# A change to a kernel

A Trainium2 kernel in raw Bass. Each change is traced through the code before it is run; then its result is given, and at the end why.

## The inputs

From the reference program:

~~~python
kernel_name = 'mk_adaln_ffn_d1_seqx_r8_2f0212'
~~~

The reference program's inputs, by name, type and shape:

~~~text
x: float32 [128, 32, 512]
itok_B_78_3631: int32 [128]
L0_cond_log_dt: float32 [32]
L0_cond_C: float32 [32, 64, 2]
L0_cond_log_A_real: float32 [32, 64]
L0_cond_A_imag: float32 [32, 64]
L0_cond_D: float32 [32]
L0_ffn_gate_w: float32 [1376, 512]
L0_ffn_up_w: float32 [1376, 512]
L0_ffn_down_w: float32 [512, 1376]
L0_ffn_gate_w_scale: float32 []
L0_ffn_up_w_scale: float32 []
L0_ffn_down_w_scale: float32 []
L0_ffn_gate_in_scale: float32 []
L0_ffn_up_in_scale: float32 []
L0_ffn_down_in_scale: float32 []
~~~

## The kernel

This version passes the check below. Parts that the changes do not touch are left out, as marked.

~~~python
from contextlib import ExitStack
import math
import numpy as np
import concourse.bass as bass
from concourse import mybir
F32 = mybir.dt.float32
F32R = mybir.dt.float32r
BF16 = mybir.dt.bfloat16
I32 = mybir.dt.int32
ALU = mybir.AluOpType
ACT = mybir.ActivationFunctionType
P = 128
B, C, L = 128, 32, 512
N = 64
I = 1376
HB = 4
NBLK = C // HB
TOK = HB * B
LB = L // P
CH = -(-I // P)
TAIL = I - (CH - 1) * P
# ... lines 22 to 30 stand in the diff
UP20 = 2.0 ** 20
DOWN20 = 2.0 ** -20
FLOOR = 1.5 * 2.0 ** -6
TOP = 448.0 * 2.0 ** -20
MAGIC = 1.5 * 2.0 ** 23
LOG2E = 1.4426950408889634
# ... lines 37 to 42 stand in the diff
def width(c):
    return P if c < CH - 1 else TAIL
def pair_rows(e):
    return (P, 2) if e < PAIRS - 1 else (TAIL, 1)
def adaln_ffn_kernel(nc, xT, xn, length, params, consts, dskip, scales, wg_d, wu_d, wd_d, out):
    kpad = nc.dram_tensor("kpad_scratch", (C, ROW), F32, kind="Internal")
    toep_d = bass.AP(kpad, 0, [[HB * ROW, NBLK], [1, P], [ROW, HB], [1, L]])
    with ExitStack() as ctx:
        def sb(name, shape, dt=F32):
            return ctx.enter_context(nc.sbuf_tensor(name, shape, dt))
        def sem(name):
            return ctx.enter_context(nc.semaphore(name))
        def bank(name):
            return ctx.enter_context(nc.psum_tensor(name, [P, 512], F32))
        gate_ps = [bank(f"gate_ps{i}") for i in range(2)]
        up_ps = [bank(f"up_ps{i}") for i in range(2)]
        down_ps = [bank(f"down_ps{i}") for i in range(2)]
        y_ps = [bank(f"y_ps{i}") for i in range(2)]
# ... lines 61 to 76 stand in the diff
        xres = [sb(f"xres{i}", [P, HB, L]) for i in range(2)]
        ym = [sb(f"ym{i}", [P, L]) for i in range(2)]
        yv = [sb(f"yv{i}", [P, 2, L]) for i in range(2)]
        yc = [sb(f"yc{i}", [P, 2, L]) for i in range(2)]
        yt = [sb(f"yt{i}", [P, 2, L]) for i in range(2)]
        yq = [sb(f"yq{i}", [P, 2, LB, TOK], BF16) for i in range(2)]
        sil = [sb(f"sil{i}", [P, TOK]) for i in range(2)]
        hv = [sb(f"hv{i}", [P, 2, TOK]) for i in range(2)]
# ... lines 85 to 114 stand in the diff
        y_ready, ym_done, yscaled = sem("y_ready"), sem("ym_done"), sem("yscaled")
        yt_done, yr_done, yq_ready = sem("yt_done"), sem("yr_done"), sem("yq_ready")
        down_ready, out_done = sem("down_ready"), sem("out_done")
        stored = [sem(f"stored{i}") for i in range(2)]
# ... lines 119 to 136 stand in the diff
                sp.dma_start(xt[par][:], xT[g]).then_inc(xt_in[par], 16)
            def load_toep(g, par):
                sp.dma_start(toep[par][:], toep_d[g]).then_inc(conv_in[par], 16)
            def load_res(g, par):
                sp.dma_start(xres[par][:], xn[:, bass.ts(g, HB), :]).then_inc(xres_in[par], 16)
            def store(g, par):
                sp.dma_start(out[:, bass.ts(g, HB), :], xres[par][:]).then_inc(stored[par], 16)
            load_x_t(0, 0)
# ... lines 145 to 152 stand in the diff
            sp.wait_ge(k_stored[0], 16)
            for h in range(HB):
                sp.dma_start(toep[0][:, h], toep_d[0, :, h]).then_inc(toep_first[h], 16)
            store_k(1)
            store_k(2)
            load_res(0, 0)
            sp.wait_ge(k_stored[1], 16)
            load_toep(1, 1)
            load_res(1, 1)
            def next_conv(g, par):
                at_least(sp, y_ready, HB * (g - 1))
                load_x_t(g, par)
                load_toep(g, par)
            def turn(g, par, half, conv):
                at_least(sp, out_done, EMPTY + HB * (g - 1))
# ... lines 168 to 170 left out
                at_least(sp, stored[par], 16 * (half + 1 - par))
                load_res(g, par)
            sp.wait_ge(k_stored[2], 16)
            next_conv(2, 0)
            next_conv(3, 1)
            with sp.Fori(0, (NBLK - 4) // 2) as j:
                turn(2 * j + 2, 0, j + 1, True)
                turn(2 * j + 3, 1, j + 1, True)
            turn(NBLK - 2, 0, NBLK // 2 - 1, False)
            turn(NBLK - 1, 1, NBLK // 2 - 1, False)
            sp.wait_ge(out_done, EMPTY + HB * (NBLK - 1))
            store(NBLK - 2, 0)
            for t in range(HB):
                sp.wait_ge(out_done, EMPTY + HB * (NBLK - 1) + t + 1)
                sp.dma_start(out[:, HB * (NBLK - 1) + t, :], xres[1][:, t, :]).then_inc(stored[1], 16)
            sp.wait_ge(stored[0], 16 * (NBLK // 2 + 1))
            sp.wait_ge(stored[1], 16 * (NBLK // 2 - 1 + HB))
# ... lines 188 to 253 stand in the diff
                at_least(act, ym_done, m + 1)
                at_least(act, yt_done, m - 1)
                nc.scalar.activation(yv[q][:, 0, :], ym[q][:], ACT.Copy, scale=fac[:, D_GATE:D_GATE + 1])
                nc.scalar.activation(yv[q][:, 1, :], ym[q][:], ACT.Copy, scale=fac[:, D_UP:D_UP + 1])
            def magnitude_y(g, h):
                m = HB * g + h
                q = h % 2
                at_least(act, yr_done, m - 1)
                nc.scalar.activation(yc[q][:, 0, :], ym[q][:], ACT.Abs, scale=fac[:, R_GATE:R_GATE + 1])
                nc.scalar.activation(yc[q][:, 1, :], ym[q][:], ACT.Abs,
                                     scale=fac[:, R_UP:R_UP + 1]).then_inc(yscaled, 1)
            def abs_prod(m, e, n):
# ... lines 266 to 268 left out
                nc.scalar.activation(hc[e % 2][0:w, 0:k], hv[e % 2][0:w, 0:k], ACT.Abs, scale=UP20).then_inc(abs_ready, 1)
            def slots(g, par, first, ahead):
                for c in range(CH):
# ... lines 272 to 276 left out
                    nc.scalar.activation(sil[b][0:w, :], gate_ps[b][0:w, :], ACT.Silu,
                                         scale=fac[0:w, S_GATE:S_GATE + 1]).then_inc(silu_done, 1)
# ... lines 279 to 286 left out
            act.wait_ge(scales_ready, 1)
# ... lines 288 to 291 left out
                if h == 0:
                    for stored_k in k_stored:
                        act.wait_ge(stored_k, 16)
            slots(0, 0, True, 2)
            with act.Fori(0, (NBLK - 4) // 2) as j:
                slots(2 * j + 1, 1, False, 2)
                slots(2 * j + 2, 0, False, 2)
            slots(NBLK - 3, 1, False, 2)
            slots(NBLK - 2, 0, False, 1)
            slots(NBLK - 1, 1, False, 0)
# ... lines 302 to 319 stand in the diff
                    if isinstance(m, int) and m < HB:
                        pe.wait_ge(toep_first[h], 16)
                    elif h == 0:
                        at_least(pe, conv_in[par], 16 * (half + par))
                    if h == 0:
                        at_least(pe, xt_in[par], 16 * (half + 1))
                    at_least(pe, ym_done, m - 1)
                for d in distances:
                    last = nc.tensor.matmul(y_ps[h % 2][:, d * P:L], toep[par][:, h, d * P:(d + 1) * P],
                                            xt[par][:, h, 0:L - d * P], start=(d == 0), stop=(d == 2))
                if d == 2:
                    last.then_inc(y_ready, 1)
            def down_part(g, par, c):
                for s in range(HB * c, HB * (c + 1)):
# ... lines 334 to 339 left out
                    mm = nc.tensor.matmul(down_ps[t % 2][:], hq[par][0:w, k, t * P:(t + 1) * P],
                                          wd[0:w, k, :], start=(k == 0), stop=(k == CH - 1))
                    if k == CH - 1:
                        mm.then_inc(down_ready, 1)
            def by_channel(h):
                pe.wait_ge(yq_ready, h + 1)
                cols = slice(h * B, (h + 1) * B)
                for c in range(2):
                    for ps, wt, version, ready in ((gate_ps, wg, 0, gate_ready), (up_ps, wu, 1, up_ready)):
                        for k in range(LB):
                            mm = nc.tensor.matmul(ps[c][:, cols], wt[:, k, c * P:(c + 1) * P],
                                                  yq[0][:, version, k, cols], start=(k == 0), stop=(k == LB - 1))
                        if h == HB - 1:
                            mm.then_inc(ready, 1)
            def slots(g, par, half, down, ahead):
                for c in range(CH):
# ... lines 356 to 358 left out
                    if not (isinstance(n, int) and n < 2):
                        at_least(pe, silu_done, n - 1)
                        at_least(pe, prod_done, n - 1)
                        for lo, hi in (((0, HB - 1), (HB - 1, HB)) if c == 0 else ((0, HB),)):
                            if c == 0:
                                at_least(pe, yq_ready, HB * g + hi)
                            cols = slice(lo * B, hi * B)
                            for ps, wt, version, ready in ((gate_ps, wg, 0, gate_ready), (up_ps, wu, 1, up_ready)):
                                for k in range(LB):
                                    mm = nc.tensor.matmul(ps[b][0:w, cols], wt[:, k, c * P:c * P + w],
                                                          yq[par][:, version, k, cols], start=(k == 0), stop=(k == LB - 1))
                                if hi == HB:
                                    mm.then_inc(ready, 1)
                    for step, h, distances in CONV_PLAN.get(c, ()):
                        if step <= ahead:
                            conv(g + step, (par + step) % 2, half + (1 if step == 2 else par), h, distances)
# ... lines 375 to 381 stand in the diff
            by_channel(1)
            conv(1, 1, 0, 0, [0, 1, 3, 2])
            by_channel(2)
            by_channel(3)
            conv(1, 1, 0, 1, [0, 1, 3])
            slots(0, 0, 0, False, 2)
            with pe.Fori(0, (NBLK - 4) // 2) as j:
                slots(2 * j + 1, 1, j, True, 2)
                slots(2 * j + 2, 0, j + 1, True, 2)
            slots(NBLK - 3, 1, (NBLK - 3) // 2, True, 2)
            slots(NBLK - 2, 0, (NBLK - 2) // 2, True, 1)
            slots(NBLK - 1, 1, None, True, 0)
            last_banks = [y_ps[0], y_ps[1], down_ps[0], down_ps[1]]
            early = CH - 3
            for t, chunks in ((0, range(early)), (1, range(early)), (0, range(early, CH)), (1, range(early, CH)),
                              (2, range(CH)), (3, range(CH))):
                for k in chunks:
                    w = width(k)
                    if t == 0:
                        pe.wait_ge(hq_ready, PAIRS * (NBLK - 1) + k // 2 + 1)
                    if t >= 2 and k == 0:
                        pe.wait_ge(out_done, EMPTY + HB * (NBLK - 1) + t - 3)
                    mm = nc.tensor.matmul(last_banks[t][:], hq[1][0:w, k, t * P:(t + 1) * P],
                                          wd[0:w, k, :], start=(k == 0), stop=(k == CH - 1))
                    if k == CH - 1:
                        mm.then_inc(down_ready, 1)
        @block.vector
# ... lines 409 to 418 stand in the diff
                link(v.tensor_scalar(x, x, -87.0, 88.0, ALU.max, ALU.min))
                link(v.tensor_scalar(kf, x, LOG2E, MAGIC, ALU.mult, ALU.add))
                link(v.tensor_scalar(kf, kf, MAGIC, None, ALU.subtract))
# ... lines 422 to 505 stand in the diff
                m = HB * g + h
                q = h % 2
                at_least(dve, y_ready, m + 1)
                at_least(dve, yscaled, m - 1)
                v.tensor_tensor(ym[q][:], y_ps[q][:], mask[:].rearrange("p k b -> p (k b)"),
                                ALU.mult).then_inc(ym_done, 1)
            def sum_y(g, h):
                m = HB * g + h
                q = h % 2
                at_least(dve, yscaled, m + 1)
                v.scalar_tensor_tensor(yt[q][:], yc[q][:], FLOOR, yv[q][:], ALU.max, ALU.add).then_inc(yt_done, 1)
            def yq_of(par, h):
                return yq[par][:, :, :, h * B:(h + 1) * B].rearrange("p v k b -> p (v k) b")
            def round_y(g, par, h):
# ... lines 520 to 523 left out
                v.scalar_tensor_tensor(yq_of(par, h), yc[q][:].rearrange("p v (k b) -> p (v k) b", k=LB), FLOOR,
                                       yt[q][:].rearrange("p v (k b) -> p (v k) b", k=LB), ALU.max, ALU.subtract,
# ... lines 526 to 529 left out
            def product(n, m, par, c):
# ... lines 531 to 535 left out
                v.scalar_tensor_tensor(hv[c // 2 % 2][0:w, c % 2], up_ps[b][0:w, :], fac[0:w, S_UP:S_UP + 1],
                                       sil[b][0:w, :], ALU.mult, ALU.mult).then_inc(prod_done, 1)
            def rounded_sum(m, e):
# ... lines 539 to 541 left out
                v.scalar_tensor_tensor(ht[e % 2][0:w, 0:k], hc[e % 2][0:w, 0:k], FLOOR, hv[e % 2][0:w, 0:k],
                                       ALU.max, ALU.add).then_inc(t_done, 1)
            def rounded(m, g, par, e):
                w, k = pair_rows(e)
                at_least(dve, t_done, m + 1)
                if e == 0:
                    at_least(dve, down_ready, READ + HB * (g - 1))
                v.scalar_tensor_tensor(hq[par][0:w, 2 * e:2 * e + k, :], hc[e % 2][0:w, 0:k], FLOOR,
                                       ht[e % 2][0:w, 0:k], ALU.max, ALU.subtract, reverse1=True).then_inc(hr_done, 1)
            def clip(m, par, e):
                w, k = pair_rows(e)
                at_least(dve, hr_done, m + 1)
                part = hq[par][0:w, 2 * e:2 * e + k, :]
                v.tensor_scalar(part, part, TOP, -TOP, ALU.min, ALU.max).then_inc(hq_ready, 1)
            def residual(g, par, half, t, ps=None):
                if t == 0:
                    at_least(dve, xres_in[par], 16 * (half + 1))
                at_least(dve, down_ready, READ + HB * g + t + 1)
                v.scalar_tensor_tensor(xres[par][:, t, :], (ps or down_ps[t % 2])[:], f(S_DOWN), xres[par][:, t, :],
                                       ALU.mult, ALU.add).then_inc(out_done, 1)
# ... lines 562 to 588 left out
                    if ahead and c in CLIP_PLAN:
                        clip_y(g + 1, 1 - par, CLIP_PLAN[c])
            mask_y(0, 0)
            mask_y(0, 1)
            for h in range(HB):
                sum_y(0, h)
                if h + 2 < HB:
                    mask_y(0, h + 2)
                round_y(0, 0, h)
# ... lines 598 to 603 stand in the diff
                slots(2 * j + 2, 0, j, False, 2)
            slots(NBLK - 3, 1, NBLK // 2 - 2, False, 2)
            slots(NBLK - 2, 0, NBLK // 2 - 2, False, 1)
            slots(NBLK - 1, 1, NBLK // 2 - 1, False, 0)
            last = PAIRS * NBLK - 1
            rounded(last - 1, NBLK - 1, 1, PAIRS - 2)
            rounded_sum(last, PAIRS - 1)
            clip(last - 1, 1, PAIRS - 2)
            rounded(last, NBLK - 1, 1, PAIRS - 1)
            clip(last, 1, PAIRS - 1)
            for t in range(HB):
                residual(NBLK - 1, 1, NBLK // 2 - 1, t, (y_ps[0], y_ps[1], down_ps[0], down_ps[1])[t])
CONV_PLAN = {
    7: [(2, 0, [0])], 8: [(2, 0, [1, 3])], 9: [(2, 0, [2]), (2, 1, [0])], 10: [(2, 1, [1, 3])],
    0: [(1, 1, [2])], 1: [(1, 2, [0])], 2: [(1, 2, [1, 3])], 3: [(1, 2, [2]), (1, 3, [0])],
    4: [(1, 3, [1, 3])], 5: [(1, 3, [2])],
}
MASK_PLAN = {9: (2, 0), 0: (1, 1), 3: (1, 2), 5: (1, 3)}
SCALE_PLAN = {0: (1, 0), 1: (1, 1), 4: (1, 2), 6: (1, 3)}
MAGNITUDE_PLAN = {1: (1, 0), 2: (1, 1), 5: (1, 2), 7: (1, 3)}
SUM_PLAN = {2: 0, 3: 1, 6: 2, 8: 3}
ROUND_PLAN = {3: 0, 4: 1, 7: 2, 9: 3}
# ... lines 626 to 641 stand in the diff
    from concourse.bass_utils import run_bass_kernel_spmd
    a = {k: np.asarray(v) for k, v in inputs.items()}
# ... lines 644 to 661 stand in the diff
    arrays = {k: np.ascontiguousarray(z) for k, z in arrays.items()}
    args = [nc.dram_tensor(k, z.shape, mybir.dt.from_np(z.dtype), kind="ExternalInput").ap() for k, z in arrays.items()]
    args.append(nc.dram_tensor("out", (B, C, L), F32, kind="ExternalOutput").ap())
    adaln_ffn_kernel(nc, *args)
    r = run_bass_kernel_spmd(nc, [arrays], core_ids=[0])
    return r.results[0]["out"]
~~~

## The check

Each version is built for the chip and then run in the instruction-level simulator with its race detector on. The run must end, and the outputs must be finite and agree with the reference within bounds. A version can fail by a data race, a semaphore race, a deadlock, NaN or inf, wrong values, a read of memory that it has not written, or a refusal by the build. The simulator fills memory that was never written with NaN and refuses most reads of bytes that still belong to an earlier tile.

## Change 1, to the kernel above

~~~diff
--- before.py
+++ after.py
@@ -22,9 +22,11 @@
 PAIRS = (CH + 1) // 2
 KA, KB = 16, 32
 M = KB + KA
+JC = C // 2
+FIRST = 2
 PADK = P - 1
 ROW = 640
-K_GROUPS = [range(0, 4), range(4, 16), range(16, 32)]
+K_GROUPS = [slice(0, FIRST), slice(FIRST, 6), slice(6, JC)]
 WARM = 14
 READ = 1
 EMPTY = 2
@@ -37,6 +39,7 @@
 LN2_HI = 0.693145751953125
 LN2_LO = 0.6931471805599453 - LN2_HI
 INV_2PI = 1.0 / (2 * math.pi)
+TURN = 6.283185
 PI2_1 = 6.28125
 PI2_2 = 2 * math.pi - PI2_1
 PI_IN = 3.1415925
@@ -61,16 +64,16 @@
         wg = sb("wg", [P, LB, I], BF16)
         wu = sb("wu", [P, LB, I], BF16)
         wd = sb("wd", [P, CH, L], BF16)
-        prm = sb("prm", [P, 5 * C])
-        cst = sb("cst", [P, M + 5 + LB])
+        prm = sb("prm", [P, 5 * JC])
+        cst = sb("cst", [P, M + 1 + LB + KA])
         scl = sb("scl", [P, 6])
-        dsk = sb("dsk", [1, C])
+        dsk = sb("dsk", [P, JC, KB])
         leni = sb("leni", [P, B], I32)
         lenf = sb("lenf", [P, B])
         mask = sb("mask", [P, LB, B])
         fac = sb("fac", [P, 10])
         R_GATE, R_UP, S_GATE, S_UP, S_DOWN, R_DOWN, T_UP, D_GATE, D_UP = range(9)
-        sm = sb("sm", [P, 40, C])
+        sm = sb("sm", [P, 40, JC])
         zrow = sb("zrow", [C, P])
         toep = [sb(f"toep{i}", [P, HB, L]) for i in range(2)]
         xt = [sb(f"xt{i}", [P, HB, L]) for i in range(2)]
@@ -85,30 +88,34 @@
         hc = [sb(f"hc{i}", [P, 2, TOK]) for i in range(2)]
         ht = [sb(f"ht{i}", [P, 2, TOK]) for i in range(2)]
         hq = [sb(f"hq{i}", [P, CH, TOK], BF16) for i in range(2)]
-        def inside(tile, lo, n):
+        def inside(tile, lo, *shape):
             flat = tile[:].rearrange("p a b -> p (a b)")
             flat = flat if flat.dtype == F32 else flat.bitcast(F32)
-            return flat[:, C * lo:C * (lo + n)].rearrange("p (c m) -> p c m", m=n)
-        ang, g1 = inside(xres[0], 0, M), inside(xres[0], M, KA)
-        turns, g2 = inside(xres[1], 0, M), inside(xres[1], M, KA)
-        dec, e2 = inside(hq[0], 0, M), inside(hq[0], M, KB)
-        esin, gcos, gsin = inside(hq[1], 0, KB), inside(hq[1], KB, KA), inside(hq[1], KB + KA, KA)
-        krow = inside(hc[0], 0, KB)[0:KA]
+            flat = flat[:, lo:lo + math.prod(shape)]
+            if len(shape) == 3:
+                return flat.rearrange("p (j t m) -> p j t m", t=shape[1], m=shape[2])
+            return flat.rearrange("p (j m) -> p j m", m=shape[1])
+        turns, whole = inside(xres[0], 0, JC, M), inside(xres[0], JC * M, JC, M)
+        wave = inside(xres[1], 0, JC, 2, M)
+        dec = inside(hq[0], 0, JC, M)
+        gu, gv = inside(hq[1], 0, JC, 2, KA), inside(hq[1], 2 * JC * KA, JC, 2, KA)
+        gk = inside(hq[1], 4 * JC * KA, JC, 2, KA)
+        krow = inside(hc[0], 0, C, KB)[0:KA]
+        parts = [slice(0, FIRST), slice(FIRST, JC)]
+        halves = [slice(0, N), slice(N, P)]
         params_in, consts_in, scales_in = sem("params_in"), sem("consts_in"), sem("scales_in")
-        weights_in = sem("weights_in")
+        gate_in, weights_in = sem("gate_in"), sem("weights_in")
         xt_in = [sem(f"xt_in{i}") for i in range(2)]
         conv_in = [sem(f"conv_in{i}") for i in range(2)]
         xres_in = [sem(f"xres_in{i}") for i in range(2)]
         chain = sem("chain")
         zeros_set, k_stored = sem("zeros_set"), [sem(f"k_stored{i}") for i in range(len(K_GROUPS))]
         toep_first = [sem(f"toep_first{h}") for h in range(HB)]
-        parts_ready, decay_ready, gabs_ready = sem("parts_ready"), sem("decay_ready"), sem("gabs_ready")
-        small_ang_ready, small_sin_ready = sem("small_ang_ready"), sem("small_sin_ready")
-        ang_ready, sin_ready = sem("ang_ready"), sem("sin_ready")
-        dec_arg_ready, dec_ready, norm_ready = sem("dec_arg_ready"), sem("dec_ready"), sem("norm_ready")
-        pool_chain = sem("pool_chain")
-        e2_ready, g_ready, scales_ready = sem("e2_ready"), sem("g_ready"), sem("scales_ready")
-        k_ready, skip_added, k_copied = sem("k_ready"), sem("skip_added"), sem("k_copied")
+        dec_arg_ready, dec_ready = sem("dec_arg_ready"), sem("dec_ready")
+        angle_ready, sines_ready = sem("angle_ready"), sem("sines_ready")
+        turns_ready, abs_turns_ready, wave_ready = sem("turns_ready"), sem("abs_turns_ready"), sem("wave_ready")
+        g_ready, scales_ready, fac_ready = sem("g_ready"), sem("scales_ready"), sem("fac_ready")
+        k_ready, k_copied = sem("k_ready"), sem("k_copied")
         gate_ready, up_ready, silu_done = sem("gate_ready"), sem("up_ready"), sem("silu_done")
         prod_done, abs_ready = sem("prod_done"), sem("abs_ready")
         t_done, hr_done, hq_ready = sem("t_done"), sem("hr_done"), sem("hq_ready")
@@ -119,18 +126,21 @@
         def at_least(eng, s, v):
             if not (isinstance(v, int) and v <= 0):
                 eng.wait_ge(s, v)
-        def k_in_bank(i):
-            hs = K_GROUPS[i]
-            bank = (down_ps[0], down_ps[1], y_ps[1])[i]
-            return (bank[0:KA, 0:len(hs) * KB].rearrange("p (h b) -> p h b", b=KB), slice(hs[0], hs[-1] + 1))
+        def k_in_bank(i, half):
+            js = K_GROUPS[i]
+            bank = (down_ps, gate_ps, up_ps)[i][half]
+            return bank[0:KA, 0:(js.stop - js.start) * KB].rearrange("p (j b) -> p j b", b=KB)
+        def rows_of_k(i, half):
+            return krow[:].rearrange("p (j f) b -> p j f b", f=2)[:, K_GROUPS[i], half]
         block = ctx.enter_context(nc.Block())
         @block.sync
         def _(sp):
             sp.dma_start(prm[:], params).then_inc(params_in, 16)
             sp.dma_start(cst[:], consts).then_inc(consts_in, 16)
+            sp.dma_start(dsk[0:1], dskip[0:1]).then_inc(consts_in, 16)
+            sp.dma_start(dsk[N:N + 1], dskip[1:2]).then_inc(consts_in, 16)
             sp.dma_start(scl[:], scales.partition_broadcast(P)).then_inc(scales_in, 16)
             sp.dma_start(leni[:], length.partition_broadcast(P)).then_inc(scales_in, 16)
-            sp.dma_start(dsk[:], dskip).then_inc(scales_in, 16)
             sp.wait_ge(zeros_set, 1)
             sp.dma_start(bass.AP(kpad, 0, [[ROW, C], [1, PADK]]), zrow[:, 0:PADK]).then_inc(stored[0], 16)
             def load_x_t(g, par):
@@ -145,8 +155,8 @@
             load_x_t(1, 1)
             sp.wait_ge(stored[0], 16)
             def store_k(b):
-                lo, n = K_GROUPS[b][0], len(K_GROUPS[b])
-                sp.wait_ge(k_copied, b + 1)
+                lo, n = 2 * K_GROUPS[b].start, 2 * (K_GROUPS[b].stop - K_GROUPS[b].start)
+                sp.wait_ge(k_copied, 2 * (b + 1))
                 sp.dma_start(bass.AP(kpad, lo * ROW + PADK, [[KB, KA], [ROW, n], [1, KB]]),
                              krow[:, lo:lo + n, :]).then_inc(k_stored[b], 16)
             store_k(0)
@@ -188,66 +198,32 @@
         @block.gpsimd
         def _(pool):
             nc.gpsimd.memset(zrow[:], 0.0).then_inc(zeros_set, 1)
-            pool.dma_start(wg[:], wg_d).then_inc(weights_in, 16)
+            pool.dma_start(wg[:], wg_d).then_inc(gate_in, 16)
             pool.dma_start(wu[:], wu_d).then_inc(weights_in, 16)
             pool.dma_start(wd[:, 0:CH - 1, :],
                            wd_d[0:(CH - 1) * P, :].rearrange("(k p) n -> p k n", p=P)).then_inc(weights_in, 16)
             pool.dma_start(wd[0:TAIL, CH - 1, :], wd_d[(CH - 1) * P:I, :]).then_inc(weights_in, 16)
-            count = [0]
-            def link(ins):
-                count[0] += 1
-                ins.then_inc(pool_chain, 1)
-                pool.wait_ge(pool_chain, count[0])
-            gp = nc.gpsimd
-            pool.wait_ge(decay_ready, 1)
-            def s(i):
-                return sm[:, i, :]
-            link(gp.tensor_scalar(s(19), s(14), -87.0, None, ALU.max))
-            link(gp.tensor_scalar(s(20), s(19), LOG2E, MAGIC, ALU.mult, ALU.add))
-            link(gp.tensor_scalar(s(20), s(20), MAGIC, None, ALU.subtract))
-            for ln2 in (LN2_HI, LN2_LO):
-                link(gp.tensor_scalar(s(21), s(20), ln2, None, ALU.mult))
-                link(gp.tensor_tensor(s(19), s(19), s(21), ALU.subtract))
-            link(gp.tensor_scalar(s(22), s(19), 1.0 / math.factorial(7), None, ALU.mult))
-            for d in range(6, 0, -1):
-                link(gp.tensor_scalar(s(22), s(22), 1.0 / math.factorial(d), None, ALU.add))
-                link(gp.tensor_tensor(s(22), s(22), s(19), ALU.mult))
-            link(gp.tensor_scalar(s(23).bitcast(I32), s(20), 127.0, 2.0 ** 23, ALU.add, ALU.mult))
-            link(gp.tensor_tensor(s(22), s(22), s(23), ALU.mult))
-            link(gp.tensor_scalar(s(23), s(23), -1.0, None, ALU.add))
-            link(gp.tensor_tensor(s(24), s(22), s(23), ALU.add))
-            gp.tensor_scalar(s(25), s(24), 1.0, None, ALU.add)
-            cr, ci, ai = (prm[:, i * C:(i + 1) * C] for i in (3, 4, 2))
-            gp.tensor_tensor(s(34), ci, ai, ALU.mult)
-            gp.tensor_tensor(s(35), cr, s(9), ALU.mult)
-            gp.tensor_tensor(s(36), cr, ai, ALU.mult)
-            link(gp.tensor_tensor(s(37), ci, s(9), ALU.mult))
-            gp.tensor_tensor(s(34), s(34), s(35), ALU.subtract)
-            link(gp.tensor_tensor(s(36), s(36), s(37), ALU.add))
-            pool.wait_ge(norm_ready, 1)
-            gp.tensor_tensor(s(34), s(34), s(32), ALU.mult)
-            gp.tensor_tensor(s(36), s(36), s(32), ALU.mult).then_inc(parts_ready, 1)
-            pool.wait_ge(dec_ready, 1)
-            pool.wait_ge(sin_ready, 3)
-            for i in range(2):
-                hs = slice(i * C // 2, (i + 1) * C // 2)
-                gp.tensor_tensor(e2[:, hs], esin[:, hs], dec[:, hs, 0:KB], ALU.mult).then_inc(e2_ready, 1)
         @block.scalar
         def _(act):
             act.wait_ge(dec_arg_ready, 1)
             nc.scalar.activation(dec, dec, ACT.Exp).then_inc(dec_ready, 1)
-            act.wait_ge(small_ang_ready, 1)
-            nc.scalar.activation(sm[:, 12:14, :], sm[:, 10:12, :], ACT.Sin).then_inc(small_sin_ready, 1)
-            act.wait_ge(ang_ready, 2)
-            nc.scalar.activation(gcos, ang[:, :, KB:], ACT.Abs).then_inc(gabs_ready, 1)
-            nc.scalar.activation(gsin, ang[:, :, KB:], ACT.Sin).then_inc(sin_ready, 1)
-            act.wait_ge(gabs_ready, 1)
-            nc.scalar.activation(gcos, gcos, ACT.Sin, bias=cst[:, M + 4:M + 5], scale=-1.0).then_inc(sin_ready, 1)
-            nc.scalar.activation(esin, ang[:, :, 0:KB], ACT.Sin, bias=cst[:, M:M + 1]).then_inc(sin_ready, 1)
+            act.wait_ge(angle_ready, 1)
+            nc.scalar.activation(sm[:, 12, :], sm[:, 10, :], ACT.Sin)
+            nc.scalar.activation(sm[:, 13, :], sm[:, 10, :], ACT.Sin, scale=0.5).then_inc(sines_ready, 1)
+            act.wait_ge(consts_in, 48)
+            for i, js in enumerate(K_GROUPS):
+                act.wait_ge(turns_ready, min(i + 1, 2))
+                nc.scalar.activation(whole[:, js], turns[:, js], ACT.Abs).then_inc(abs_turns_ready, 1)
+                nc.scalar.activation(wave[:, js, 1], turns[:, js], ACT.Sin, scale=-TURN)
+                act.wait_ge(abs_turns_ready, i + 1)
+                nc.scalar.activation(wave[:, js, 0], whole[:, js], ACT.Sin, bias=cst[:, M:M + 1],
+                                     scale=-TURN).then_inc(wave_ready, 1)
             for i in range(len(K_GROUPS)):
-                act.wait_ge(skip_added, i + 1)
-                k_all, hs = k_in_bank(i)
-                nc.scalar.copy(krow[:, hs, :], k_all).then_inc(k_copied, 1)
+                for half in range(2):
+                    act.wait_ge(k_ready, 2 * i + half + 1)
+                    nc.scalar.copy(rows_of_k(i, half), k_in_bank(i, half)).then_inc(k_copied, 1)
+            act.wait_ge(fac_ready, 1)
+            nc.scalar.activation(sil[0][:, 0:1], fac[:, 0:1], ACT.Silu)
             def scale_y(g, h):
                 m = HB * g + h
                 q = h % 2
@@ -302,18 +278,32 @@
             abs_prod(PAIRS * NBLK - 1, PAIRS - 1, CH * NBLK)
         @block.tensor
         def _(pe):
-            pe.wait_ge(e2_ready, 1)
-            pe.wait_ge(g_ready, 1)
-            for i, hs in enumerate(K_GROUPS):
-                if hs[-1] >= C // 2:
-                    pe.wait_ge(e2_ready, 2)
-                for h in hs:
-                    last = nc.tensor.matmul(k_in_bank(i)[0][:, h - hs[0]], g1[:, h], e2[:, h], start=True, stop=True)
-                last.then_inc(k_ready, 1)
-            pe.wait_ge(weights_in, 64)
+            pe.wait_ge(consts_in, 48)
+            for i, js in enumerate(K_GROUPS):
+                for half in range(2):
+                    row = slice(N * half, N * half + 1)
+                    nc.tensor.matmul(k_in_bank(i, half).rearrange("p j b -> p (j b)"),
+                                     cst[row, M + 1 + LB:M + 1 + LB + KA],
+                                     dsk[row, js].rearrange("p j b -> p (j b)"), start=True, stop=False)
+            def k_of(i):
+                js = K_GROUPS[i]
+                pe.wait_ge(g_ready, i + 1)
+                for j in range(js.start, js.stop):
+                    for t in range(2):
+                        for half, rows in enumerate(halves):
+                            last = j == js.stop - 1 and t == 1
+                            mm = nc.tensor.matmul(k_in_bank(i, half)[:, j - js.start], gk[rows, j, t],
+                                                  wave[rows, j, t, 0:KB], start=False, stop=last)
+                            if last:
+                                mm.then_inc(k_ready, 1)
+            k_of(0)
+            pe.wait_ge(gate_in, 16)
             for n in range(WARM):
-                last = nc.tensor.matmul(up_ps[n % 2][:], wg[:, 0, 0:P], wg[:, 0, 0:512], start=True, stop=True)
-            last.then_inc(down_ready, READ)
+                nc.tensor.matmul(y_ps[n % 2][:], wg[:, 0, 0:P], wg[:, 0, 0:512], start=True, stop=True)
+            k_of(1)
+            k_of(2)
+            pe.wait_ge(weights_in, 48)
+            pe.wait_ge(k_copied, 2 * len(K_GROUPS))
             def conv(g, par, half, h, distances):
                 m = HB * g + h
                 if distances[0] == 0:
@@ -375,7 +365,6 @@
                     if down:
                         down_part(g - 1, 1 - par, c)
             conv(0, 0, 0, 0, [0, 1, 3, 2])
-            pe.wait_ge(k_copied, len(K_GROUPS))
             for h in range(1, HB):
                 conv(0, 0, 0, h, [0, 1, 3, 2])
             by_channel(0)
@@ -409,10 +398,14 @@
         def _(dve):
             v = nc.vector
             done = [0]
-            def link(ins):
+            def did(ins):
                 done[0] += 1
                 ins.then_inc(chain, 1)
-                dve.wait_ge(chain, done[0])
+                return done[0]
+            def after(tag):
+                dve.wait_ge(chain, tag)
+            def link(ins):
+                after(did(ins))
             def s(i, n=1):
                 return sm[:, i:i + n, :]
             def exp_parts(x, kf, r, q, two_k):
@@ -422,84 +415,156 @@
                 link(v.scalar_tensor_tensor(r, kf, -LN2_HI, x, ALU.mult, ALU.add))
                 link(v.scalar_tensor_tensor(r, kf, -LN2_LO, r, ALU.mult, ALU.add))
                 link(v.tensor_scalar(q, r, 1.0 / math.factorial(7), None, ALU.mult))
+                two = did(v.tensor_scalar(two_k.bitcast(I32), kf, 127.0, 2.0 ** 23, ALU.add, ALU.mult))
                 for d in range(6, 0, -1):
-                    link(v.scalar_tensor_tensor(q, q, 1.0 / math.factorial(d), r, ALU.add, ALU.mult))
-                link(v.tensor_scalar(two_k.bitcast(I32), kf, 127.0, 2.0 ** 23, ALU.add, ALU.mult))
+                    last = did(v.scalar_tensor_tensor(q, q, 1.0 / math.factorial(d), r, ALU.add, ALU.mult))
+                    after(last)
             v.memset(fac[:], 0.0).then_inc(out_done, EMPTY)
             dve.wait_ge(params_in, 16)
             pr = prm[:].rearrange("p (f h) -> p f h", f=5)
+            ai, cr, ci = (pr[:, i:i + 1, :] for i in (2, 3, 4))
             exp_parts(pr[:, 0:2, :], s(0, 2), s(2, 2), s(4, 2), s(6, 2))
             link(v.scalar_tensor_tensor(s(8, 2), s(4, 2), 1.0, s(6, 2), ALU.add, ALU.mult))
-            v.scalar_tensor_tensor(s(14), s(9), -1.0, s(8), ALU.mult, ALU.mult).then_inc(decay_ready, 1)
-            link(v.tensor_tensor(s(15), pr[:, 2:3, :], s(8), ALU.mult))
-            dve.wait_ge(consts_in, 16)
-            def by_h(ap, m):
-                return ap.rearrange("p o h -> p h o").broadcast_to([P, C, m])
-            multipliers = cst[:, 0:M].rearrange("p (o m) -> p o m", o=1).broadcast_to([P, C, M])
-            v.tensor_tensor(dec, by_h(s(14), M), multipliers, ALU.mult).then_inc(dec_arg_ready, 1)
-            v.tensor_tensor(ang, by_h(s(15), M), multipliers, ALU.mult)
-            ai = pr[:, 2:3, :]
-            v.scalar_tensor_tensor(s(32), s(9), 0.5, s(9), ALU.mult, ALU.mult)
-            v.scalar_tensor_tensor(s(33), ai, 0.5, ai, ALU.mult, ALU.mult)
-            link(v.tensor_scalar(s(16), s(15), 0.5, None, ALU.mult))
-            ang_b, ang_a, turns_b, turns_a = ang[:, :, 0:KB], ang[:, :, KB:], turns[:, :, 0:KB], turns[:, :, KB:]
-            v.tensor_scalar(turns_b, ang_b, INV_2PI, cst[:, M + 1:M + 2], ALU.mult, ALU.add)
-            v.tensor_scalar(turns_a, ang_a, INV_2PI, MAGIC, ALU.mult, ALU.add)
-            v.tensor_tensor(s(32), s(32), s(33), ALU.add)
-            link(v.tensor_scalar(s(17, 2), s(15, 2), INV_2PI, MAGIC, ALU.mult, ALU.add))
-            v.reciprocal(s(32), s(32)).then_inc(norm_ready, 1)
-            v.tensor_scalar(turns_b, turns_b, MAGIC, MAGIC, ALU.add, ALU.subtract)
-            v.tensor_scalar(turns_a, turns_a, MAGIC, None, ALU.subtract)
-            link(v.tensor_scalar(s(17, 2), s(17, 2), MAGIC, None, ALU.subtract))
-            v.scalar_tensor_tensor(ang, turns, -PI2_1, ang, ALU.mult, ALU.add)
-            link(v.scalar_tensor_tensor(s(10, 2), s(17, 2), -PI2_1, s(15, 2), ALU.mult, ALU.add))
-            v.scalar_tensor_tensor(ang, turns, -PI2_2, ang, ALU.mult, ALU.add)
-            link(v.scalar_tensor_tensor(s(10, 2), s(17, 2), -PI2_2, s(10, 2), ALU.mult, ALU.add))
-            v.tensor_scalar(s(10, 2), s(10, 2), PI_IN, -PI_IN, ALU.min, ALU.max).then_inc(small_ang_ready, 1)
-            v.tensor_scalar(ang_a, ang_a, PI_IN, -PI_IN, ALU.min, ALU.max).then_inc(ang_ready, 1)
-            v.tensor_scalar(ang_b, ang_b, cst[:, M + 2:M + 3], cst[:, M + 3:M + 4], ALU.min, ALU.max).then_inc(ang_ready, 1)
-            dve.wait_ge(parts_ready, 1)
-            dve.wait_ge(small_sin_ready, 1)
-            link(v.scalar_tensor_tensor(s(26), s(13), -2.0, s(13), ALU.mult, ALU.mult))
-            v.tensor_tensor(s(27), s(12), s(25), ALU.mult)
-            link(v.tensor_tensor(s(26), s(26), s(25), ALU.mult))
-            link(v.tensor_tensor(s(26), s(26), s(24), ALU.add))
-            v.tensor_tensor(s(29), s(36), s(27), ALU.mult)
-            v.tensor_tensor(s(31), s(34), s(27), ALU.mult)
-            v.tensor_tensor(s(28), s(34), s(26), ALU.mult)
-            link(v.tensor_tensor(s(30), s(36), s(26), ALU.mult))
-            v.tensor_tensor(sm[0:N, 38, :], sm[0:N, 28, :], sm[0:N, 29, :], ALU.add)
-            v.tensor_tensor(sm[0:N, 39, :], sm[0:N, 30, :], sm[0:N, 31, :], ALU.subtract)
-            v.tensor_tensor(sm[N:P, 38, :], sm[N:P, 30, :], sm[N:P, 31, :], ALU.subtract)
-            link(v.scalar_tensor_tensor(sm[N:P, 39, :], sm[N:P, 28, :], -1.0, sm[N:P, 29, :], ALU.mult, ALU.subtract))
+            dt, ar = s(8), s(9)
+            decay, theta = s(14), s(15)
+            x_done = did(v.scalar_tensor_tensor(decay, ar, -1.0, dt, ALU.mult, ALU.mult))
+            theta_done = did(v.tensor_tensor(theta, ai, dt, ALU.mult))
+            dve.wait_ge(consts_in, 48)
+            def by_j(ap, js, m):
+                return ap[:, :, js].rearrange("p o j -> p j o").broadcast_to([P, js.stop - js.start, m])
+            def multipliers(js):
+                return cst[:, 0:M].rearrange("p (o m) -> p o m", o=1).broadcast_to([P, js.stop - js.start, M])
+            every = slice(0, JC)
+            after(x_done)
+            v.tensor_tensor(dec, by_j(decay, every, M), multipliers(every), ALU.mult).then_inc(dec_arg_ready, 1)
+            kt, r, tau = s(16), s(10), s(18)
+            x, kx, rx, qx, two_x, less = s(19), s(20), s(21), s(22), s(23), s(17)
+            expm1, expx = s(24), s(25)
+            norm, half, gre, gim = s(32), s(33), s(34), s(36)
+            after(theta_done)
+            a = did(v.tensor_scalar(kt, theta, INV_2PI, MAGIC, ALU.mult, ALU.add))
+            b = did(v.tensor_scalar(x, decay, -87.0, None, ALU.max))
+            after(a)
+            a = did(v.tensor_scalar(kt, kt, MAGIC, None, ALU.subtract))
+            after(b)
+            b = did(v.tensor_scalar(kx, x, LOG2E, MAGIC, ALU.mult, ALU.add))
+            after(a)
+            a = did(v.scalar_tensor_tensor(r, kt, -PI2_1, theta, ALU.mult, ALU.add))
+            after(b)
+            b = did(v.tensor_scalar(kx, kx, MAGIC, None, ALU.subtract))
+            after(a)
+            a = did(v.scalar_tensor_tensor(r, kt, -PI2_2, r, ALU.mult, ALU.add))
+            after(b)
+            b = did(v.scalar_tensor_tensor(rx, kx, -LN2_HI, x, ALU.mult, ALU.add))
+            after(a)
+            a = did(v.tensor_scalar(tau, r, INV_2PI, None, ALU.mult))
+            after(b)
+            b = did(v.scalar_tensor_tensor(rx, kx, -LN2_LO, rx, ALU.mult, ALU.add))
+            after(a)
+            js = parts[0]
+            a = did(v.tensor_tensor(turns[:, js], by_j(tau, js, M), multipliers(js), ALU.mult))
+            v.tensor_scalar(r, r, PI_IN, -PI_IN, ALU.min, ALU.max).then_inc(angle_ready, 1)
+            after(b)
+            b = did(v.tensor_scalar(qx, rx, 1.0 / math.factorial(7), None, ALU.mult))
+            after(a)
+            a = did(v.tensor_scalar(whole[:, js], turns[:, js], MAGIC, MAGIC, ALU.add, ALU.subtract))
+            after(b)
+            b = did(v.scalar_tensor_tensor(qx, qx, 1.0 / math.factorial(6), rx, ALU.add, ALU.mult))
+            after(a)
+            v.tensor_tensor(turns[:, js], turns[:, js], whole[:, js], ALU.subtract).then_inc(turns_ready, 1)
+            js = parts[1]
+            a = did(v.tensor_tensor(turns[:, js], by_j(tau, js, M), multipliers(js), ALU.mult))
+            after(b)
+            b = did(v.scalar_tensor_tensor(qx, qx, 1.0 / math.factorial(5), rx, ALU.add, ALU.mult))
+            after(a)
+            a = did(v.tensor_scalar(whole[:, js], turns[:, js], MAGIC, MAGIC, ALU.add, ALU.subtract))
+            after(b)
+            b = did(v.scalar_tensor_tensor(qx, qx, 1.0 / math.factorial(4), rx, ALU.add, ALU.mult))
+            after(a)
+            v.tensor_tensor(turns[:, js], turns[:, js], whole[:, js], ALU.subtract).then_inc(turns_ready, 1)
+            c = did(v.scalar_tensor_tensor(norm, ar, 0.5, ar, ALU.mult, ALU.mult))
+            after(b)
+            b = did(v.scalar_tensor_tensor(qx, qx, 1.0 / math.factorial(3), rx, ALU.add, ALU.mult))
+            c = did(v.scalar_tensor_tensor(half, ai, 0.5, ai, ALU.mult, ALU.mult))
+            two = did(v.tensor_scalar(two_x.bitcast(I32), kx, 127.0, 2.0 ** 23, ALU.add, ALU.mult))
+            after(b)
+            b = did(v.scalar_tensor_tensor(qx, qx, 1.0 / math.factorial(2), rx, ALU.add, ALU.mult))
+            after(c)
+            c = did(v.tensor_tensor(norm, norm, half, ALU.add))
+            p1 = did(v.tensor_tensor(gre, ci, ai, ALU.mult))
+            after(b)
+            b = did(v.scalar_tensor_tensor(qx, qx, 1.0, rx, ALU.add, ALU.mult))
+            after(c)
+            c = did(v.reciprocal(norm, norm))
+            p2 = did(v.tensor_tensor(s(35), cr, ar, ALU.mult))
+            after(b)
+            b = did(v.tensor_tensor(qx, qx, two_x, ALU.mult))
+            q1 = did(v.tensor_tensor(gim, cr, ai, ALU.mult))
+            one = did(v.tensor_scalar(less, two_x, -1.0, None, ALU.add))
+            q2 = did(v.tensor_tensor(s(37), ci, ar, ALU.mult))
+            after(one)
+            b = did(v.tensor_tensor(expm1, qx, less, ALU.add))
+            p1 = did(v.tensor_tensor(gre, gre, s(35), ALU.subtract))
+            after(q2)
+            q1 = did(v.tensor_tensor(gim, gim, s(37), ALU.add))
+            after(b)
+            b = did(v.tensor_scalar(expx, expm1, 1.0, None, ALU.add))
+            after(q1)
+            p1 = did(v.tensor_tensor(gre, gre, norm, ALU.mult))
+            q1 = did(v.tensor_tensor(gim, gim, norm, ALU.mult))
+            dve.wait_ge(sines_ready, 1)
+            sr, si = s(26), s(27)
+            after(max(b, p1, q1))
+            a = did(v.scalar_tensor_tensor(sr, s(13), -2.0, s(13), ALU.mult, ALU.mult))
+            i_done = did(v.tensor_tensor(si, s(12), expx, ALU.mult))
+            after(a)
+            a = did(v.tensor_tensor(sr, sr, expx, ALU.mult))
+            after(i_done)
+            m2 = did(v.tensor_tensor(s(29), gim, si, ALU.mult))
+            after(a)
+            a = did(v.tensor_tensor(sr, sr, expm1, ALU.add))
+            m4 = did(v.tensor_tensor(s(31), gre, si, ALU.mult))
+            after(a)
+            m1 = did(v.tensor_tensor(s(28), gre, sr, ALU.mult))
+            m3 = did(v.tensor_tensor(s(30), gim, sr, ALU.mult))
+            after(max(m1, m2))
+            v.tensor_tensor(s(38), s(28), s(29), ALU.add)
+            after(max(m3, m4))
+            a = did(v.tensor_tensor(s(39), s(31), s(30), ALU.subtract))
             dve.wait_ge(dec_ready, 1)
-            dve.wait_ge(sin_ready, 2)
-            v.tensor_tensor(g1, gcos, by_h(s(38), KA), ALU.mult)
-            link(v.tensor_tensor(g2, gsin, by_h(s(39), KA), ALU.mult))
-            link(v.tensor_tensor(g1, g1, g2, ALU.add))
-            v.tensor_tensor(g1, g1, dec[:, :, KB:], ALU.mult).then_inc(g_ready, 1)
-            dve.wait_ge(scales_in, 48)
-            for i in range(len(K_GROUPS)):
-                dve.wait_ge(k_ready, i + 1)
-                k_all, hs = k_in_bank(i)
-                k0 = k_all[0:1, :, 0]
-                v.tensor_tensor(k0, k0, dsk[:, hs], ALU.add).then_inc(skip_added, 1)
+            def pair_by_j(ap, js, m):
+                n = js.stop - js.start
+                return ap[:, :, js].rearrange("p (o t) j -> p j t o", t=1).broadcast_to([P, n, 2, m])
+            for i, js in enumerate(K_GROUPS):
+                n = js.stop - js.start
+                dve.wait_ge(wave_ready, i + 1)
+                after(a)
+                w = did(v.tensor_tensor(wave[:, js], wave[:, js],
+                                        dec[:, js].rearrange("p j (t m) -> p j t m", t=1).broadcast_to([P, n, 2, M]),
+                                        ALU.mult))
+                after(w)
+                v.tensor_tensor(gu[:, js], wave[:, js, :, KB:], pair_by_j(s(38), js, KA), ALU.mult)
+                w = did(v.tensor_tensor(gv[:, js], wave[:, js, :, KB:], pair_by_j(s(39), js, KA), ALU.mult))
+                after(w)
+                v.tensor_tensor(gk[:, js, 0], gu[:, js, 0], gv[:, js, 1], ALU.add)
+                v.tensor_tensor(gk[:, js, 1], gv[:, js, 0], gu[:, js, 1], ALU.subtract).then_inc(g_ready, 1)
+            dve.wait_ge(scales_in, 32)
             def f(i):
                 return fac[:, i:i + 1]
             def sc(i):
                 return scl[:, i:i + 1]
             v.reciprocal(f(R_GATE), sc(0))
             v.reciprocal(f(R_UP), sc(1))
-            v.reciprocal(f(R_DOWN), sc(2))
+            v.reciprocal(f(R_DOWN), sc(2)).then_inc(down_ready, READ)
             v.scalar_tensor_tensor(f(S_GATE), sc(0), UP20, sc(3), ALU.mult, ALU.mult)
             v.tensor_tensor(f(T_UP), sc(1), sc(4), ALU.mult)
             link(v.scalar_tensor_tensor(f(S_DOWN), sc(2), UP20, sc(5), ALU.mult, ALU.mult))
             v.tensor_tensor(f(S_UP), f(T_UP), f(R_DOWN), ALU.mult)
             v.tensor_scalar(f(D_GATE), f(R_GATE), DOWN20, None, ALU.mult)
-            link(v.tensor_scalar(f(D_UP), f(R_UP), DOWN20, None, ALU.mult))
+            v.tensor_scalar(f(D_UP), f(R_UP), DOWN20, None, ALU.mult).then_inc(fac_ready, 1)
             link(v.tensor_copy(lenf[:], leni[:]))
             for k in range(LB):
-                last = v.tensor_scalar(mask[:, k, :], lenf[:], cst[:, M + 5 + k:M + 6 + k], None, ALU.is_gt)
+                last = v.tensor_scalar(mask[:, k, :], lenf[:], cst[:, M + 1 + k:M + 2 + k], None, ALU.is_gt)
             last.then_inc(scales_ready, 1)
             dve.wait_ge(scales_ready, 1)
             def mask_y(g, h):
@@ -598,6 +663,7 @@
                 if h + 2 == HB:
                     mask_y(1, 0)
                 clip_y(0, 0, h)
+            dve.wait_ge(k_ready, 2 * len(K_GROUPS))
             slots(0, 0, None, True, 2)
             with dve.Fori(0, (NBLK - 4) // 2) as j:
                 slots(2 * j + 1, 1, j, False, 2)
@@ -626,16 +692,12 @@
 CLIP_PLAN = {3: 0, 4: 1, 7: 2, 9: 3}
 OUT_SLOTS = [3, 6, 8, 10]
 def trig_constants():
-    t = np.zeros((P, M + 5 + LB), np.float32)
+    t = np.zeros((P, M + 1 + LB + KA), np.float32)
     t[:, 0:KB] = np.arange(KB)
     t[:, KB:M] = KB * np.arange(KA)
-    phase = np.where(np.arange(P) < N, math.pi / 2, 0.0)
-    t[:, M] = phase
-    t[:, M + 1] = phase / (2 * math.pi)
-    t[:, M + 2] = PI_IN - phase
-    t[:, M + 3] = -PI_IN - phase
-    t[:, M + 4] = math.pi / 2
-    t[:, M + 5:] = np.arange(P)[:, None] + P * np.arange(LB)[None, :]
+    t[:, M] = math.pi / 2
+    t[:, M + 1:M + 1 + LB] = np.arange(P)[:, None] + P * np.arange(LB)[None, :]
+    t[0, M + 1 + LB] = t[N, M + 1 + LB] = 1.0
     return t
 def kernel(**inputs):
     import concourse.bacc as bacc
@@ -644,18 +706,20 @@
     x = a["x"]
     xt = x.transpose(1, 2, 0).reshape(NBLK, HB, LB, P, B)[:, :, :, ::-1, :]
     xt = xt.transpose(0, 3, 1, 2, 4).reshape(NBLK, P, HB, L)
-    def both(z):
-        return np.concatenate([z.T, z.T], axis=0)
-    params = np.concatenate([
-        np.broadcast_to(a["L0_cond_log_dt"][None, :], (P, C)), both(a["L0_cond_log_A_real"]),
-        both(a["L0_cond_A_imag"]), both(a["L0_cond_C"][..., 0]), both(a["L0_cond_C"][..., 1])], axis=1)
+    def by_channel(z):
+        return z.reshape(JC, 2, N).transpose(1, 2, 0).reshape(P, JC)
+    log_dt = np.broadcast_to(a["L0_cond_log_dt"][:, None], (C, N))
+    params = np.concatenate([by_channel(z) for z in (
+        log_dt, a["L0_cond_log_A_real"], a["L0_cond_A_imag"], a["L0_cond_C"][..., 0], a["L0_cond_C"][..., 1])], axis=1)
+    skip = np.zeros((2, JC, KB), np.float32)
+    skip[:, :, 0] = a["L0_cond_D"].reshape(JC, 2).T
     scales = np.stack([a[f"L0_ffn_{n}"].reshape(()) for n in
                        ("gate_in_scale", "up_in_scale", "down_in_scale", "gate_w_scale", "up_w_scale", "down_w_scale")])
     def by_k(w):
         return w.T.reshape(LB, P, I).transpose(1, 0, 2)
     arrays = {
         "in_xT": xt, "in_x": x, "in_length": a["itok_B_78_3631"], "in_params": params, "in_consts": trig_constants(),
-        "in_D": a["L0_cond_D"].reshape(1, C), "in_scales": scales,
+        "in_D": skip, "in_scales": scales,
         "in_gate": by_k(a["L0_ffn_gate_w"]), "in_up": by_k(a["L0_ffn_up_w"]), "in_down": a["L0_ffn_down_w"].T,
     }
     nc = bacc.Bacc("TRN2", target_bir_lowering=False, num_devices=1)
~~~

### Trace

1. Hunks in order.
- Constants: JC=16, FIRST=2. K_GROUPS become pair slices 0:2, 2:6, 6:16.
- TURN is added.
- Tiles: prm, sm and cst are resized. dsk becomes [P,16,32].
- `inside` now takes a float offset and a shape. Scratch views change in xres[0], xres[1], hq[0] and hq[1].
- Semaphores: gate_in, angle_ready, sines_ready, turns_ready, abs_turns_ready, wave_ready and fac_ready are new. Several are dropped.
- `k_in_bank` uses down_ps, gate_ps and up_ps by half; `rows_of_k` is new.
- sync: two dsk loads count on consts_in, and store_k waits for 2*(b+1).
- gpsimd: the arithmetic is removed, and wg counts on gate_in.
- scalar: Exp, Sin and Abs per group, six copies, and an early Silu.
- tensor: skip matmuls, `k_of`, warm-up into y_ps, and a moved k_copied wait.
- vector: tagged chain, new K arithmetic, down_ready's READ increment, a k_ready wait.
- host: cst layout, params by channel pair, skip array.

2. Do the scratch views fit and stay disjoint? xres[0] holds 4*512=2048 floats. turns takes 0..767 and whole 768..1535. wave is 16*2*48=1536 floats of xres[1]. hq is 11*512 bf16, or 2816 floats: dec takes 768, and gu, gv, gk lie at 0, 512, 1024 and end at 1536. krow is 32*32=1024, exactly hc[0]. They fit. Tile growth: dsk +1920 B, cst +48 B, prm -320 B, sm -2560 B, so the total falls.

3. DMA counts. consts_in receives cst, `dsk[0:1]` and `dsk[N:N+1]`: 48. The vector, scalar and tensor queues all wait for the full 48, so a partial sum cannot pass. scales_in receives scl and leni: 32, as waited. gate_in gets 16 and weights_in 3*16=48. The tensor queue waits for gate_in before wg is used and for weights_in before wu and wd are used.

4. Is unwritten dsk read? Only partitions 0 and 64 are loaded. The skip matmuls use `row = slice(N * half, N * half + 1)`, which is partition 0 or 64. cst is loaded on all partitions; columns 53..68 hold 1.0 at column 53 of rows 0 and 64 and zeros elsewhere there. K=1 operands both start at 0 or both at 64, which are legal row positions.

5. PSUM accumulation. Bank widths are 64, 128 and 320 columns. Each of the six banks gets one `start=True` skip matmul over its whole width, then only `start=False`. The Trainium skill's PSUM page says that `first_mm` clears the bank's bits and that later matmuls add where bits are set; every used column's bit is set by the skip matmul. No second group opens in any of these banks. Could the two row tiles hit one bank together? Half 0 (rows 0-63) writes index 0 of the pair, half 1 index 1, so no bank is shared between row tiles.

6. Reading those banks. k_ready rises for group i half 0, then half 1, at the last j with t=1. The scalar queue waits for `2 * i + half + 1`: 1, 2, up to 6. At value 1 the remaining matmul writes down_ps[1], while the copy reads down_ps[0]. Warm-up now writes y_ps, which nobody reads before `conv` restarts it. The queue then waits for k_copied 6, before `by_channel` restarts gate_ps and up_ps and before any down_part. No collision is left.

7. First part of the vector chain. In `exp_parts`, `two` reads kf, closed by earlier links, and the final `after(last)` exceeds its tag. decay waits as x_done, theta as theta_done. The two streams alternate: kt, kt-MAGIC, r, r, tau, turns each follow `after(a)`; x, kx, kx, rx, rx, qx each follow `after(b)`. The clamp of r in place comes after tau is complete, since `after(a)` stands before turns.

8. Second part. norm's add waits for the tag of `half`, which is later than norm's own. `qx*two_x` waits for the last qx, and two_x has a smaller tag. expm1 waits for `one`, later than qx and p2, so `gre - s35` is covered too. gim waits for q2. The scaling by norm waits for q1, later than gre's subtraction and the reciprocal. s38 waits for m1 and m2; s39 for m3 and m4. Every same-engine read of a new value has a wait.

9. Sharing of whole and turns with the scalar queue. Part 0 is j 0:2, part 1 is 2:16. Scalar overwrites whole with Abs after `min(i + 1, 2)`: group 0 at 1, groups 1 and 2 at 2. The counted vector op is the one that reads whole, so its read is finished. While scalar works on j 0:2, vector writes j 2:16, other bytes. The cosine waits for abs_turns_ready i+1. The sign-carrying sine counts through wave_ready on the next scalar op of the FIFO.

10. Shapes of the group loop. wave[:, js] is [P,n,2,48], dec broadcast over t with step 0, and pair_by_j is [P,n,2,16]. That is three free dimensions with partition 0 start on both inputs, which fits `tensor_tensor`'s three 3-D patterns. gk is formed after `after(w)`, and g_ready sits on its second half.

11. Are the values right? wave holds cos and -sin. With G=Gr+iGi, the needed pair is Gr·cos + Gi·(-sin) and Gi·cos - Gr·(-sin). `gu[0]+gv[1]` and `gv[0]-gu[1]` give these when s38=Gr and s39=Gi. C/A with A=-ar+i·ai has real part ci·ai-cr·ar and imaginary part -(cr·ai+ci·ar). gim is the negated imaginary part, so Gr=gre·sr+gim·si and Gi=gre·si-gim·sr, as s28+s29 and s31-s30 give. norm is 2/|A|². Dropping whole turns from theta is harmless because the multipliers are integers. Sine arguments stay within 0.5*6.283185=3.1415925, below pi; cosine arguments within about ±1.571.

12. Channel order. The host puts channel 2j+half on partitions 64*half+n. `rows_of_k` writes row 2j+half, and skip uses the same reshape. store_k rows are 0..3, 4..11, 12..31: toep_first needs 0..3, load_toep(1) 4..7 after k_stored[1], and group 2's 8..11 come after all stores.

13. Does moving READ to vector make a semaphore race? Tensor's first down_ready increment needs hq_ready, which vector raises long after the reciprocal. The first waited value, 1 at g=1, is already supplied by vector's own earlier op. Later values count four per block, as before.

14. Reuse and cycles. load_res(0,0) and load_res(1,1) follow store_k(2), hence k_copied 6, hence all K matmuls. hq[1] is first rewritten after `dve.wait_ge(k_ready, 2 * len(K_GROUPS))`. hc[0] is guarded by the k_stored waits on scalar. The early Silu reads fac after fac_ready and writes sil[0], rewritten only after scalar's wait for gate_ready, which follows vector's waits for scalar's later yscaled. Scalar's copies need only tensor, tensor needs g_ready, and vector needs wave_ready, raised before the copies; no cycle forms. The removed pool waits left with pool's arithmetic.

15. Forecast: a pass. The riskiest new access is the in-place reuse of whole by scalar, closed by `act.wait_ge(turns_ready, min(i + 1, 2))`; next is gk under hq[1], closed by the k_ready wait. The omitted lines are unlikely to use dropped names. Remaining doubt is over a hidden builder rule or the two engines counting down_ready.

Verdict before the run: it passes the check (chance of passing: 84 in 100).

### Result

The version passed the check.

## Why change 1 passed

A near version failed with a data race:

~~~text
RaceCondition: Single-core race (core 0)
READ(sm) without proper synchronization with prior op WRITE(sm) which is DVE instruction #28, but this READ is only synchronized with DVE instructions through #27.
Prior Instruction I-2335 : DVE TensorScalarPtr wait:S[chain]>=24 out=[dt.float32@sm_set+336:[[640, 128], [1, 16]]] in=[dt.float32@sm_set+320:[[640, 128], [1, 16]], -0.0000014286068202862268, dt.float32@sm_set+336:[[640, 128], [1, 16]]] op0=AluOpType.mult reverse0=False op1=AluOpType.add reverse1=False apply_transpose=False is_tensor_scalar_addr=False is_scalar_tensor_tensor=True is_tensor_tensor_scan=False negate_second_output=False  update:S[chain]++1
[cut]
~~~

From that version to this one (the hunks that bear on the fault; 19 others are left out):

~~~diff
--- before.py
+++ after.py
@@ -457,5 +464,6 @@
             js = parts[0]
             a = did(v.tensor_tensor(turns[:, js], by_j(tau, js, M), multipliers(js), ALU.mult))
-            clamped = v.tensor_scalar(r, r, PI_IN, -PI_IN, ALU.min, ALU.max).then_inc(angle_ready, 1)
+            v.tensor_scalar(r, r, PI_IN, -PI_IN, ALU.min, ALU.max).then_inc(angle_ready, 1)
+            after(b)
             b = did(v.tensor_scalar(qx, rx, 1.0 / math.factorial(7), None, ALU.mult))
             after(a)
@@ -507,4 +515,5 @@
             dve.wait_ge(sines_ready, 1)
             sr, si = s(26), s(27)
+            after(max(b, p1, q1))
             a = did(v.scalar_tensor_tensor(sr, s(13), -2.0, s(13), ALU.mult, ALU.mult))
             i_done = did(v.tensor_tensor(si, s(12), expx, ALU.mult))
~~~

The easiest place to break is the interleaving of two vector streams, where `did` and `after` take the place of `link`, which waits at once. Each `after(tag)` must cover the last writer of whatever is read next.

The near version shows this. Its message names a write at `sm_set+336`. With 16 columns per row of `sm`, that is row 21, `rx`. The input at +320 is row 20, `kx`, and the constant is `-LN2_LO`. So the writer is `rx, kx, -LN2_LO, rx`.

By the printed lines its tag is 26. It waits for 24, as the message says, and the `tau` operation just before it has tag 25. The near version then waited only for `after(a)`, which is 25, issued `turns` and the clamp, and went straight to `qx` from `rx`. That fits "only synchronized with DVE instructions through #27". The message does not name the reader, so `qx` is likely.

This version puts `after(b)`, 26, before `qx`. The rule comes from the message: a read must be synchronized with the prior write. The VectorE page likewise says that DRAIN does not make a same-engine read-after-write safe. It also says that one intervening operation removed the stale read it measured, and two stood here, so harm on the chip is not shown (not run).

`after(max(b, p1, q1))` closes a like gap: `si` reads `expx`, whose tag nothing earlier waits for (not run alone).

The trace in hindsight. The forecast was right. Steps 7 and 8 decided it: they walk the tags and find `qx` behind `after(b)`, which is what the near version lacked.

Step 7 has one false statement: "kt, kt-MAGIC, r, r, tau, turns each follow `after(a)`", and likewise "x" among those that follow `after(b)`. The first `kt` and `x` both follow only `after(theta_done)`, tag 16, which covers `theta` and `decay`.

Step 13's claim that tensor's first increment "needs hq_ready" and step 14's guard on `hc[0]` rest partly on left-out lines. The pass settles, for the simulator, the doubts over a builder rule and the two engines counting `down_ready`.

To carry over. When a wait after every vector instruction is replaced by tagged waits on interleaved streams, number the tags and check that each read's latest wait reaches the tag of the last write to that operand, even with other instructions in between.
